# Vision state-space block with four-direction selective scan and normalised attention

A Trainium2 kernel in raw Bass, and a series of changes to it. Each change is traced through the code, then its result is given.

For each of `NB` = 8 images the engines run four phases, `front`, `scan_phase`, `back` and `attention`, over one large SBUF tensor `area` whose regions are reused from phase to phase, with `ps` as the PSUM buffer. The scan phase walks four directions `k`, six chunks of 384 positions and 16 states: GpSimd forms `dbu` and carries the state in `hst`, the vector engine scans into `hb` and multiplies into `hc`, the tensor engine supplies the B and C rows, and the scalar engine evaluates activations. Ordering between engines is by hand-written semaphores, most with thresholds computed from `b`, `g`, `g16` or `g48`, some with a starting credit given by `sem_inc`. At the end of each phase the tensor, vector, scalar and GpSimd engines drain, add one to `phase` and wait for all four. Before the batch loop every engine waits on `prepared`, which the vector engine raises as it writes the constants.

## The inputs

The reference program's inputs, by name, type and shape:

~~~text
x: float32 [8, 192, 48, 48]
L0_conv_in_proj_w: float32 [768, 192]
L0_conv_conv_w: float32 [384, 1, 3, 3]
L0_conv_conv_b: float32 [384]
L0_conv_x_proj_w: float32 [4, 44, 384]
L0_conv_dt_w: float32 [4, 384, 12]
L0_conv_dt_b: float32 [4, 384]
L0_conv_A_logs: float32 [1536, 16]
L0_conv_Ds: float32 [1536]
L0_conv_ln_w: float32 [384]
L0_conv_ln_b: float32 [384]
L0_conv_out_proj_w: float32 [192, 384]
L1_conv_w_qkv: float32 [576, 192]
L1_conv_b_qkv: float32 [576]
L1_conv_w_dw: float32 [576, 1, 3, 3]
L1_conv_b_dw: float32 [576]
L1_conv_w_proj: float32 [192, 192]
L1_conv_b_proj: float32 [192]
L1_conv_temperature: float32 [4, 1, 1]
~~~

## The kernel

This version passes the check below. Parts that the changes do not touch are left out, as marked.

~~~python
from contextlib import ExitStack
import numpy as np
import concourse.bass as bass
from concourse import mybir
F32 = mybir.dt.float32
BF16 = mybir.dt.bfloat16
ALU = mybir.AluOpType
ACT = mybir.ActivationFunctionType
ds = bass.ds
NB, C, H, W = 8, 192, 48, 48
L = H * W
CP = 96
CT = C // CP
DI = 384
J = DI // 128
K, N, R = 4, 16, 12
CH = 8 * W
NC = L // CH
HP = H + 2
PAD = HP * HP
JC = J * CH
HEADS, HD = 4, 48
PAIRS = HEADS // 2
MT = L // 128
QC = 2 * CH
QT = 6
GN_OPS = 22
LN65536 = 16.0 * float(np.log(2.0))
U = 0
DTS = U + 2 * J * L
BC = DTS + L
Y = BC + K * L // 2
XS = Y + J * L
DEL, DU, DBU, HB, HC = (XS + 2 * i * JC for i in range(5))
BS = HC + 2 * JC
SCAN_END = BS + 2 * CH
XPAD = Y
X = XPAD + J * PAD + 4
XN = X + CT * L + 160
RES = XN + CT * L
Z = J * L
SQ = 0
Q = 0
KZ = Q + PAIRS * L
V = KZ + HEADS * L
VT = V + PAIRS * L
XP2 = VT + MT * PAIRS * 128
XP2C = XN + CT * L + 8
PB = XN
AREA = XP2C + PAD + 4
assert XP2 + 2 * PAD <= X and SCAN_END <= AREA and RES + K * CH <= AREA
def build(nc, t, out, upto=4, dump=None):
    ctx = ExitStack()
    with ctx:
        def sb(name, shape, dt=F32):
            return ctx.enter_context(nc.sbuf_tensor(name, shape, dt))
        def sem(name):
            return ctx.enter_context(nc.semaphore(name))
        w_in = sb("w_in", [CP, CT, 2 * DI])
        w_xbc = sb("w_xbc", [128, J, K, 96])
        w_xdt = sb("w_xdt", [128, J, 2, 128])
        w_dt = sb("w_dt", [128, K, DI])
# ... lines 63 to 76 left out
        b_qkv = sb("b_qkv", [128, QT])
        w_dw = sb("w_dw", [128, QT, 9])
        b_dw = sb("b_dw", [128, QT])
        w_pr = sb("w_pr", [128, PAIRS, C])
        b_pr = sb("b_pr", [CP, CT])
        t_q = sb("t_q", [128, PAIRS])
        t_all = sb("t_all", [128, HEADS])
        t_neg = sb("t_neg", [128, HEADS])
        hones = sb("hones", [128, 128])
        hind = sb("hind", [128, 2])
        ssel = sb("ssel", [128, 2])
        eps5 = sb("eps5", [128, 1])
        ones = sb("ones", [128, 1])
        ln_shift = sb("ln_shift", [128, 1])
        hst = sb("hst", [128, N, J])
        gst = sb("gst", [CP, CT, 6, 6])
        gmv = sb("gmv", [CP, CT, 2])
        gdm = sb("gdm", [CP, CT])
        gd2 = sb("gd2", [CP, CT])
        gq = sb("gq", [CP, CT])
        gmean = sb("gmean", [CP, CT])
        gstd = sb("gstd", [CP, CT])
        grs = sb("grs", [CP, 2, CT])
        gnb = sb("gnb", [CP, 2, CT])
        kn = sb("kn", [128, PAIRS, 2 * MT])
        ksc = sb("ksc", [128, PAIRS, 2 * MT])
        area = sb("area", [128, AREA])
        ps = ctx.enter_context(nc.psum_tensor("ps", [128, 8, 512], F32))
        def ar(off, n, p0=0, p1=128):
            return area[p0:p1, off:off + n]
        u_v = ar(U, 2 * J * L).rearrange("p (o j l) -> p o j l", o=2, j=J)
        dts = ar(DTS, L)
        bc = area[0:96, BC:BC + K * L // 2].bitcast(BF16).rearrange("p (k l) -> p k l", k=K)
        y_v = ar(Y, J * L).rearrange("p (j l) -> p j l", j=J)
        dlt = ar(DEL, 2 * JC).rearrange("p (b j l) -> p b j l", b=2, j=J)
        du = ar(DU, 2 * JC).rearrange("p (b j l) -> p b j l", b=2, j=J)
        dbu = ar(DBU, 2 * JC).rearrange("p (b j l) -> p b j l", b=2, j=J)
        hb = ar(HB, 2 * JC).rearrange("p (b j l) -> p b j l", b=2, j=J)
        hc = ar(HC, 2 * JC).rearrange("p (b j l) -> p b j l", b=2, j=J)
        bs = ar(BS, 2 * CH).rearrange("p (b l) -> p b l", b=2)
        xpad = ar(XPAD, J * PAD).rearrange("p (j h w) -> p j h w", j=J, h=HP)
        x_v = ar(X, CT * L, 0, CP).rearrange("p (t l) -> p t l", t=CT)
        xn = ar(XN, CT * L, 0, CP).rearrange("p (t l) -> p t l", t=CT)
        res = ar(RES, K * CH).rearrange("p (k l) -> p k l", k=K)
        z_v = ar(Z, J * L).rearrange("p (j l) -> p j l", j=J)
        sq_v = ar(SQ, J * L).rearrange("p (j l) -> p j l", j=J)
        q_v = ar(Q, PAIRS * L).rearrange("p (i l) -> p i l", i=PAIRS)
        kz = ar(KZ, HEADS * L).rearrange("p (i l) -> p i l", i=HEADS)
        v_v = ar(V, PAIRS * L).rearrange("p (i l) -> p i l", i=PAIRS)
        vt = ar(VT, MT * PAIRS * 128).rearrange("p (m i c) -> p m i c", m=MT, i=PAIRS)
        xp2 = [ar(o, PAD).rearrange("p (h w) -> p h w", h=HP) for o in (XP2, XP2 + PAD, XP2C)]
        pb = ar(PB, 4 * QC).rearrange("p (b l) -> p b l", b=4)
        sqq = [ar(XN, L), ar(XP2, L)]
        sqk = [ar(XN + L, L), ar(XP2 + PAD, L)]
        spread = ar(KZ, PAIRS * L).rearrange("p (i m c) -> p i m c", i=PAIRS, m=MT)
        consts = sem("consts")
        prepared = sem("prepared")
        exp_a = sem("exp_a")
        phase = sem("phase")
# ... lines 136 to 154 left out
        dbus = sem("dbus")
        carry = sem("carry")
        hcs = sem("hcs")
        ysum = sem("ysum")
        yev = sem("yev")
# ... lines 160 to 182 left out
        qn = sem("qn")
        kzs = sem("kzs")
        vt_mm = sem("vt_mm")
        vt_ev = sem("vt_ev")
# ... lines 187 to 206 left out
        def barrier(e, b, i):
            e.drain().then_inc(phase, 1)
            e.wait_ge(phase, b * 16 + 4 * (i + 1))
        def wait_stored(e, b):
            if upto >= 4:
                e.wait_ge(stored, b * 16 + 16)
        def walk(e, body):
            for k in range(K):
                last, nxt = ((k - 1, NC - 1) if k else None), ((k + 1, 0) if k < K - 1 else None)
                body(k, 0, 0, last, (k, 1))
                with e.Fori(0, 2) as cc:
                    c = e.snap(2 * cc)
                    body(k, c + 1, 1, (k, c), (k, c + 2))
                    body(k, c + 2, 0, (k, c + 1), (k, c + 3))
                body(k, NC - 1, 1, (k, NC - 2), nxt)
        def pos(k, c):
            return c * CH if k < 2 else (NC - 1) * CH - c * CH
        def rev(ap, k):
            return ap if k < 2 else ap[:, ::-1]
        ps3 = ps[:, 2:5, 0:CH]
        py3 = ps[:, 5:8, 0:CH]
        @block.sync
        def _(e):
            for dst, src in loads:
                e.dma_start(dst, src).then_inc(consts, 16)
            e.wait_ge(prepared, 8)
            with e.Fori(0, NB) as b:
                xb = t["x"][ds(b, 1)].rearrange("o (t p) l -> p (o t) l", p=CP)
                e.dma_start(x_v, xb).then_inc(x_in, 16)
                if upto >= 3:
                    e.wait_ge(phase, b * 16 + 8)
                    e.dma_start(x_v, xb).then_inc(x_in, 16)
                if upto >= 4:
                    e.wait_ge(x2s, b * 12 + 16)
                    e.dma_start(out[ds(b, 1)].rearrange("o (t p) l -> p (o t) l", p=CP), x_v).then_inc(stored, 16)
                    e.wait_ge(stored, b * 16 + 16)
                    e.wait_ge(phase, b * 16 + 16)
            if dump:
                e.wait_ge(phase, (NB - 1) * 16 + 4 * upto)
                e.dma_start(out, dump(area)).then_inc(stored, 16)
                e.wait_ge(stored, 16)
            else:
                e.wait_ge(stored, NB * 16)
        @block.tensor
        def _(e):
            e.wait_ge(consts, 16 * len(loads))
            e.wait_ge(prepared, 8)
            def group_sums(b, q):
                g = b * 2 + q
                e.wait_ge(gn_v, g * GN_OPS + 14)
                e.matmul(ps[0:CP, 7, 0:CT], gmat[:], gmv[:, :, 0], start=True, stop=True).then_inc(gn_p, 1)
                e.wait_ge(gn_v, g * GN_OPS + 18)
                e.matmul(ps[0:CP, 7, 8:8 + CT], gmat[:], gq[:], start=True, stop=True).then_inc(gn_p, 1)
            def front(b):
                group_sums(b, 0)
                e.wait_ge(gn_v, b * 2 * GN_OPS + GN_OPS)
                with e.Fori(0, 3) as cc:
                    for s in range(2):
                        for j in range(J):
# ... lines 266 to 285 left out
            def scan_phase(b):
                def delta_tile(k, c, j):
                    e.matmul(ps[:, 0, 0:CH], w_dt[:, k, j * 128:(j + 1) * 128], dts[:, ds(pos(k, c), CH)],
                             start=True, stop=True).then_inc(dp_mm, 1)
                def b_row(k, c, n):
                    e.matmul(ps[:, 0, 0:CH], sel[:, n], bc[:, k, ds(pos(k, c), CH)],
                             start=True, stop=True).then_inc(b_mm, 1)
                def c_row(k, c, n):
                    e.matmul(ps[:, 1, 0:CH], sel[:, N + n], bc[:, k, ds(pos(k, c), CH)],
                             start=True, stop=True).then_inc(c_mm, 1)
# ... lines 296 to 300 left out
                for n in range(4):
                    if n == 0:
                        e.wait_ge(dp_rd, b * 72 + 3)
                    else:
                        e.wait_ge(b_sb, b * 384 + n)
                    b_row(0, 0, n)
                def body(k, c, par, last, nxt):
                    g = e.snap(b * 24 + (c + k * NC))
                    g16, g3 = e.snap(g * 16), e.snap(g * 3)
                    for i in range(N):
                        e.wait_ge(hcs, g16 + (i + 2))
                        if i < N - 1 or nxt:
                            c_row(*((k, c, i + 1) if i < N - 1 else (*nxt, 0)))
                        if i == 0:
                            e.wait_ge(yev, g + 1)
# ... lines 316 to 318 left out
                        if i < N - 4 or nxt:
                            if nxt and i in (2, 4, 6):
                                e.wait_ge(dp_rd, g3 + (3 + i // 2))
                            else:
                                e.wait_ge(b_sb, g16 + (i + 4))
                            b_row(*((k, c, i + 4) if i < N - 4 else (*nxt, i + 4 - N)))
                        if nxt and i in (1, 3, 5):
                            e.wait_ge(b_sb, g16 + (i + 5))
                            delta_tile(*nxt, i // 2)
                walk(e, body)
# ... lines 329 to 363 left out
            def attention(b):
# ... lines 365 to 375 left out
                for p in range(PAIRS):
# ... lines 377 to 395 left out
                    e.wait_ge(qn, b * 12 + (6 * p + 6 + 2))
                    e.wait_ge(kzs, b * 4 + (2 * p + 2))
                    e.wait_ge(k_ac, b * 2 + (p + 1))
                    with e.Fori(0, 3) as c:
                        turn = e.snap(b * 6 + c + 3 * p)
                        base = e.snap(turn * 36)
                        def scores(w):
                            m, h = divmod(w, 2)
                            e.wait_ge(ex, base + (w + 1))
                            for s in range(2):
                                i = e.matmul(ps[:, 2 * (w % 3) + s, 0:CH], kz[:, 2 * p + h, m * 128:(m + 1) * 128],
                                             q_v[:, p, ds(c * QC + s * CH, CH)], start=True, stop=True)
                            i.then_inc(s_mm, 1)
                        def values(w):
                            m, h = divmod(w, 2)
                            e.wait_ge(ex, base + (w + 4))
                            if w == 0:
                                e.wait_ge(o_ev, turn + 1)
                            for s in range(2):
                                i = e.matmul(ps[64 * h:64 * h + 64, 6 + s, 0:CH], vt[:, m, p, 64 * h:64 * h + 64],
                                             pb[:, w % 4, s * CH:(s + 1) * CH], start=m == 0, stop=m == MT - 1)
                            i.then_inc(pv, 1)
# ... lines 418 to 445 left out
                            e.wait_ge(x2s, b * 12 + cc * 4 + (2 * s + h + 1))
                            for p in range(PAIRS):
                                m = e.matmul(ps[0:CP, 2 + 2 * s + h, 0:CH], w_pr[:, p, h * CP:(h + 1) * CP],
                                             q_v[:, p, ds(cc * 2 * CH + s * CH, CH)], start=p == 0, stop=p == PAIRS - 1)
                            m.then_inc(p_mm, 1)
            with e.Fori(0, NB) as b:
                for i, f in enumerate((front, scan_phase, back, attention)[:upto]):
                    f(b)
                    barrier(e, b, i)
                wait_stored(e, b)
        @block.vector
        def _(e):
            e.memset(ones[:], 1.0).then_inc(prepared, 1)
            e.memset(eps5[:], 1e-5).then_inc(prepared, 1)
            e.memset(ln_shift[:], 0.5 * LN65536).then_inc(prepared, 1)
            e.wait_ge(consts, 16 * len(loads))
            e.tensor_copy(sel[:].rearrange("p n m -> p (n m)"), area[0:96, 0:2 * N * 128]).then_inc(prepared, 1)
            e.scalar_tensor_tensor(out=t_neg[:], in0=t_all[:], scalar=-1.0, in1=t_all[:],
                                   op0=ALU.mult, op1=ALU.min).then_inc(prepared, 1)
            e.tensor_tensor(d_sum[:], d_skip[:, :, 0:2], d_skip[:, :, 2:4], ALU.add).then_inc(prepared, 1)
            e.wait_ge(prepared, 6)
            e.tensor_tensor(d_sum[:, :, 0], d_sum[:, :, 0], d_sum[:, :, 1], ALU.add).then_inc(prepared, 1)
            e.wait_ge(exp_a, 1)
            e.tensor_scalar(a_neg[:], a_neg[:], -1.0, None, ALU.mult).then_inc(prepared, 1)
            for s, v in ((xp_sp, 12), (scan, 3), (hcs, 1), (yev, 1), (cen, 2), (x1s, 4), (x2s, 4), (qn, 2), (nrm, 10)):
                e.sem_inc(s, v)
            e.wait_ge(prepared, 8)
            def groupnorm(b, q):
                g = e.snap((b * 2 + q) * GN_OPS)
                for k in range(CT):
                    for i in range(6):
                        e.bn_stats(gst[:, k, i], x_v[:, k, i * CH:(i + 1) * CH]).then_inc(gn_v, 1)
                e.wait_ge(gn_v, g + 12)
                for k in range(CT):
                    e.bn_aggr(gmv[:, k], gst[:, k].rearrange("p a c -> p (a c)")).then_inc(gn_v, 1)
                e.wait_ge(gn_v, g + 14)
                e.wait_ge(gn_p, b * 4 + (2 * q + 1))
                e.tensor_tensor(gdm[:], gmv[:, :, 0], ps[0:CP, 7, 0:CT], ALU.subtract).then_inc(gn_v, 1)
                e.tensor_copy(gmean[:], ps[0:CP, 7, 0:CT]).then_inc(gn_v, 1)
                e.wait_ge(gn_v, g + 16)
                e.tensor_tensor(gd2[:], gdm[:], gdm[:], ALU.mult).then_inc(gn_v, 1)
                e.wait_ge(gn_v, g + 17)
                e.tensor_tensor(gq[:], gd2[:], gmv[:, :, 1], ALU.add).then_inc(gn_v, 1)
                e.wait_ge(gn_a, b * 2 + (q + 1))
                e.reciprocal(grs[:, q], gstd[:]).then_inc(gn_v, 1)
                e.wait_ge(gn_v, g + 19)
                e.scalar_tensor_tensor(out=gnb[:, q], in0=gmean[:], scalar=-1.0, in1=grs[:, q],
                                       op0=ALU.mult, op1=ALU.mult).then_inc(gn_v, 1)
                e.wait_ge(gn_v, g + 20)
                normalise(q, gn_v)
            def normalise(q, done):
                for k in range(CT):
                    e.tensor_scalar(xn[:, k], x_v[:, k], grs[:, q, k:k + 1], gnb[:, q, k:k + 1],
                                    ALU.mult, ALU.add).then_inc(done, 1)
            def front(b):
                e.wait_ge(x_in, b * (32 if upto >= 3 else 16) + 16)
                groupnorm(b, 0)
                e.wait_ge(in_ev, b * 18 + 24)
                e.wait_ge(pad0, b + 1)
                for tap in range(9):
                    dy, dx = divmod(tap, 3)
                    for j in range(J):
                        acc = u_v[:, 0, j].rearrange("p (h w) -> p h w", h=H)
                        src = xpad[:, j, dy:dy + H, dx:dx + W]
                        if tap == 0:
                            e.tensor_scalar(acc, src, w_cv[:, j, 0:1], b_cv[:, j:j + 1],
                                            ALU.mult, ALU.add).then_inc(conv, 1)
                        else:
                            e.wait_ge(conv, b * 27 + (3 * tap - 2 + j))
                            e.scalar_tensor_tensor(out=acc, in0=src, scalar=w_cv[:, j, tap:tap + 1], in1=acc,
                                                   op0=ALU.mult, op1=ALU.add).then_inc(conv, 1)
                with e.Fori(0, NC) as c:
                    s = e.snap(b * 72 + c * 12)
# ... lines 519 to 526 left out
            def scan_phase(b):
                def delta(g, par, k, c, v):
                    e.wait_ge(dp_a, g * 9 + 9)
                    e.tensor_tensor(dlt[:, par], dlt[:, par], du[:, par], ALU.add).then_inc(dp_v, 1)
                    e.wait_ge(dp_v, v + 1)
                    e.tensor_tensor(du[:, par], dlt[:, par], u_v[:, k % 2, :, ds(pos(k, c), CH)], ALU.mult)\
                        .then_inc(dp_v, 1)
                def add_y(k, c):
                    if k == 0:
                        for j in range(J):
                            m = e.scalar_tensor_tensor(out=y_v[:, j, ds(pos(k, c), CH)], in0=u_v[:, 0, j, ds(pos(k, c), CH)],
                                                       scalar=d_sum[:, j, 0:1], in1=ps[:, 5 + j, 0:CH],
                                                       op0=ALU.mult, op1=ALU.add)
                    elif k % 2 == 0:
                        o = y_v[:, :, ds(pos(k, c), CH)]
                        m = e.tensor_tensor(o, o, py3, ALU.add)
                    else:
                        w0 = c * 8 if k < 2 else (NC - 1) * 8 - c * 8
                        o = y_v.rearrange("p j (h w) -> p j w h", h=H)[:, :, ds(w0, 8), :]
                        m = e.tensor_tensor(o, o, py3.rearrange("p j (w h) -> p j w h", w=8), ALU.add)
                    m.then_inc(yev, 1)
                g0 = e.snap(b * 24)
                delta(g0, 0, 0, 0, e.snap(g0 * 2))
                def body(k, c, par, last, nxt):
                    g = e.snap(b * 24 + (c + k * NC))
                    g16, g48 = e.snap(g * 16), e.snap(g * 48)
                    for i in range(N):
                        e.wait_ge(dbus, g16 + (2 + i + 1))
                        e.wait_ge(carry, g16 + (i + 1))
                        e.wait_ge(carry, g16 + (i + 15))
                        e.wait_ge(hcs, g16 + i)
                        for j in range(J):
                            e.wait_ge(da, g48 + (3 * i + j + 1))
                            e.tensor_tensor_scan(rev(hb[:, i % 2, j], k), rev(ps[:, 2 + j, 0:CH], k),
                                                 rev(dbu[:, i % 2, j], k), hst[:, i, j:j + 1],
                                                 ALU.mult, ALU.add).then_inc(scan, 1)
                        if i == 0 and last:
                            e.wait_ge(ysum, g16 + 2)
                            e.wait_ge(yev, g)
                            add_y(*last)
                        if i >= 1:
                            times_c(g16, g48, i - 1)
                        if nxt and i == 12:
                            delta(g + 1, 1 - par, *nxt, g * 2 + 2)
                    times_c(g16, g48, N - 1)
                def times_c(g16, g48, i):
                    e.wait_ge(scan, g48 + (3 + 3 * i + 3))
                    e.wait_ge(c_mm, g16 + (i + 1))
                    e.wait_ge(ysum, g16 + (i + 1))
                    e.tensor_tensor(hc[:, i % 2], hb[:, i % 2], ps[:, 1:2, 0:CH].broadcast_to([128, J, CH]),
                                    ALU.mult).then_inc(hcs, 1)
                walk(e, body)
                e.wait_ge(ysum, b * 384 + 384 + 2)
                e.wait_ge(yev, b * 24 + 24)
                add_y(K - 1, NC - 1)
            def back(b):
                n0 = e.snap(b * 32)
                e.wait_ge(x_in, b * 32 + 32)
                normalise(0, nrm)
                with e.Fori(0, 3) as cc:
                    for s in range(2):
                        o = y_v[:, :, ds(cc * 2 * CH + s * CH, CH)]
                        e.wait_ge(mu_mm, b * 6 + cc * 2 + (s + 1))
                        e.tensor_tensor(o, o, ps[:, 6 + s:7 + s, 0:CH].broadcast_to([128, J, CH]),
                                        ALU.subtract).then_inc(cen, 1)
                e.wait_ge(z_ge, b * 18 + 24)
                with e.Fori(0, 3) as cc:
                    for s in range(2):
# ... lines 595 to 598 left out
                        e.wait_ge(cen, b * 6 + 8)
                        e.tensor_tensor(o, o, ps[:, s:s + 1, 0:CH].broadcast_to([128, J, CH]), ALU.mult).then_inc(nrm, 1)
                        e.wait_ge(nrm, k + 1)
                        for j in range(J):
                            e.tensor_scalar(o[:, j], o[:, j], ln_w[:, j:j + 1], ln_b[:, j:j + 1],
                                            ALU.mult, ALU.add).then_inc(nrm, 1)
                        e.wait_ge(nrm, k + 4)
                        e.tensor_tensor(o, o, zz, ALU.mult).then_inc(nrm, 1)
                with e.Fori(0, 3) as cc:
                    for s in range(2):
# ... lines 609 to 612 left out
            def attention(b):
# ... lines 614 to 616 left out
                def conv_tile(i):
                    p, kind = divmod(i, 3)
                    e.wait_ge(qk_ev, b * 36 + (6 * i + 6 + 2))
                    dst = (q_v[:, p], kz[:, 2 * p], v_v[:, p])[kind].rearrange("p (h w) -> p h w", h=H)
                    for tap in range(9):
                        dy, dx = divmod(tap, 3)
                        for half in range(2):
# ... lines 624 to 626 left out
                            if tap == 0:
                                e.tensor_scalar(acc, src, w_dw[:, i, 0:1], b_dw[:, i:i + 1],
                                                ALU.mult, ALU.add).then_inc(cv2, 1)
                            else:
                                e.wait_ge(cv2, b * 108 + (18 * i + 2 * tap - 1 + half))
                                e.scalar_tensor_tensor(out=acc, in0=src, scalar=w_dw[:, i, tap:tap + 1], in1=acc,
                                                       op0=ALU.mult, op1=ALU.add).then_inc(cv2, 1)
                def norms(p):
                    for c in range(NC):
                        e.wait_ge(n_mm, b * 14 + (7 * p + c + 1))
                        e.tensor_scalar(ps[:, c % 2, 0:CH], ps[:, c % 2, 0:CH], 1e-24, None, ALU.max).then_inc(n_cl, 1)
                        if c:
                            scale_q(p, c - 1)
                    scale_q(p, NC - 1)
                    e.wait_ge(k_ac, b * 2 + (p + 1))
                    e.tensor_scalar(kn[:, p], kn[:, p], 1e-12, None, ALU.max).then_inc(k_v, 1)
                    e.wait_ge(k_v, b * 4 + (2 * p + 1))
                    e.reciprocal(ksc[:, p], kn[:, p]).then_inc(k_v, 1)
                def scale_q(p, c):
                    o = q_v[:, p, c * CH:(c + 1) * CH]
                    e.wait_ge(n_ac, b * 24 + (12 * p + 2 * c + 2))
                    e.scalar_tensor_tensor(out=o, in0=o, scalar=t_q[:, p:p + 1], in1=ps[:, c % 2, 0:CH],
                                           op0=ALU.mult, op1=ALU.mult).then_inc(qn, 1)
                for p in range(PAIRS):
                    for i in range(3 * p, 3 * p + 3):
# ... lines 652 to 654 left out
                for p in range(PAIRS):
# ... lines 656 to 658 left out
                    e.tensor_copy(spread[:, p].rearrange("p m (h c) -> p (m h) c", h=2),
                                  kn[:, p].rearrange("p (m c) -> p m c", c=1).broadcast_to([128, 2 * MT, 64]))\
                        .then_inc(r_v, 1)
                for p in range(PAIRS):
                    for g in range(5):
# ... lines 664 to 666 left out
                        e.wait_ge(r_mm, b * 12 + (q + 3))
                        e.tensor_tensor(o, o, ps[:, 2 + q % 2, 0:n], ALU.mult).then_inc(on, 1)
                with e.Fori(0, 3) as cc:
                    for s in range(2):
# ... lines 671 to 674 left out
                                                   in1=xo, op0=ALU.add, op1=ALU.add).then_inc(x2s, 1)
            with e.Fori(0, NB) as b:
                for i, f in enumerate((front, scan_phase, back, attention)[:upto]):
                    f(b)
                    barrier(e, b, i)
                wait_stored(e, b)
        @block.scalar
        def _(e):
            e.wait_ge(consts, 16 * len(loads))
            e.activation(a_neg[:], a_neg[:], ACT.Exp).then_inc(exp_a, 1)
            for s, v in ((in_ev, 6), (xp_ev, 5), (z_ge, 6), (qk_ev, 2), (ex, 3), (o_ev, 1)):
                e.sem_inc(s, v)
            e.wait_ge(prepared, 8)
            def group_std(b, q):
                e.wait_ge(gn_p, b * 4 + (2 * q + 2))
                e.activation(gstd[:], ps[0:CP, 7, 8:8 + CT], ACT.Sqrt, bias=eps5[0:CP]).then_inc(gn_a, 1)
            def front(b):
                group_std(b, 0)
                with e.Fori(0, 3) as cc:
                    for s in range(2):
                        for j in range(J):
                            e.wait_ge(in_mm, b * 18 + cc * 6 + (3 * s + j + 1))
                            e.activation(xpad[:, j, ds(cc * 16 + (8 * s + 1), 8), 1:1 + W],
                                         ps[:, 3 * s + j, 0:CH].rearrange("p (h w) -> p h w", w=W),
                                         ACT.Copy).then_inc(in_ev, 1)
# ... lines 700 to 712 left out
            def scan_phase(b):
                def read_delta(g, par, k, j):
                    e.wait_ge(dp_mm, g * 3 + (j + 1))
                    e.activation(du[:, par, j], ps[:, 0, 0:CH], ACT.Abs, bias=b_dt[:, j, k:k + 1]).then_inc(dp_a, 1)
                    e.activation(dlt[:, par, j], ps[:, 0, 0:CH], ACT.Relu, bias=b_dt[:, j, k:k + 1]).then_inc(dp_rd, 1)
                def log1p_exp(g, par, j):
                    e.wait_ge(dp_a, g * 9 + (3 * j + 1))
                    e.activation(du[:, par, j], du[:, par, j], ACT.Exp, scale=-1.0).then_inc(dp_a, 1)
                    e.wait_ge(dp_a, g * 9 + (3 * j + 2))
                    e.activation(du[:, par, j], du[:, par, j], ACT.Ln, bias=1.0).then_inc(dp_a, 1)
                def b_copy(g16, n):
                    e.wait_ge(b_mm, g16 + (n + 1))
                    e.wait_ge(dbus, g16 + (n + 1))
                    e.activation(bs[:, n % 2], ps[:, 0, 0:CH], ACT.Copy).then_inc(b_sb, 1)
                g0 = e.snap(b * 24)
# ... lines 728 to 733 left out
                def body(k, c, par, last, nxt):
                    g = e.snap(b * 24 + (c + k * NC))
                    g16, g48 = e.snap(g * 16), e.snap(g * 48)
                    e.wait_ge(dp_v, g * 2 + 1)
                    for i in range(N):
# ... lines 739 to 742 left out
                        if i < N - 2 or nxt:
                            b_copy(g16, i + 2)
                        if nxt and i in (3, 5, 7):
                            if i == 3:
                                e.wait_ge(dbus, g16 + 2)
                            read_delta(g + 1, 1 - par, nxt[0], (i - 3) // 2)
                        if nxt and i in (4, 6, 8):
# ... lines 750 to 769 left out
            def attention(b):
# ... lines 771 to 780 left out
                for p in range(PAIRS):
                    e.wait_ge(cv2, b * 108 + (54 * p + 18))
                    e.activation(sqq[p], q_v[:, p], ACT.Square).then_inc(qsq, 1)
                    e.wait_ge(cv2, b * 108 + (54 * p + 36))
                    e.activation(sqk[p], kz[:, 2 * p], ACT.Square).then_inc(qsq, 1)
                    for g in range(5):
                        n = (min(4 * g + 4, MT) - 4 * g) * 128
# ... lines 788 to 811 left out
                        e.activation(q_v[:, p, ds(c * QC, QC)].rearrange("p (s l) -> p s l", s=2),
                                     ps[:, 6:8, 0:CH], ACT.Copy).then_inc(o_ev, 1)
            with e.Fori(0, NB) as b:
                for i, f in enumerate((front, scan_phase, back, attention)[:upto]):
                    f(b)
                    barrier(e, b, i)
                wait_stored(e, b)
        @block.gpsimd
        def _(e):
            e.memset(hst[:], 0.0).then_inc(carry, 16)
            for s, v in ((dbus, 2), (ysum, 2), (pv, 4)):
                e.sem_inc(s, v)
            e.wait_ge(prepared, 8)
            def clear_border(v):
                e.memset(v[..., 0:1, :], 0.0)
                e.memset(v[..., HP - 1:HP, :], 0.0)
                e.memset(v[..., 1:HP - 1, 0:1], 0.0)
                return e.memset(v[..., 1:HP - 1, HP - 1:HP], 0.0)
            def front(b):
                clear_border(xpad).then_inc(pad0, 1)
            def scan_phase(b):
                g0 = e.snap(b * 24)
                g016 = e.snap(b * 384)
                e.wait_ge(dp_v, g0 * 2 + 2)
                for q in range(2):
                    e.wait_ge(b_sb, g016 + (q + 1))
                    e.tensor_tensor(dbu[:, q % 2], du[:, 0], bs[:, q % 2:q % 2 + 1].broadcast_to([128, J, CH]),
                                    ALU.mult).then_inc(dbus, 1)
                def body(k, c, par, last, nxt):
                    g = e.snap(b * 24 + (c + k * NC))
                    g16, g48 = e.snap(g * 16), e.snap(g * 48)
                    for i in range(N):
                        e.wait_ge(scan, g48 + (3 * i + 6))
                        if isinstance(c, int) and c == NC - 1:
                            e.memset(hst[:, i], 0.0).then_inc(carry, 1)
                        else:
                            e.tensor_tensor(hst[:, i], hb[:, i % 2, :, CH - 1 if k < 2 else 0], ones[:].broadcast_to([128, J]),
                                            ALU.mult).then_inc(carry, 1)
                        if i < N - 2 or nxt:
                            if i == N - 2:
                                e.wait_ge(dp_v, g * 2 + 4)
                            e.wait_ge(b_sb, g16 + (i + 3))
                            e.tensor_tensor(dbu[:, i % 2], du[:, par if i < N - 2 else 1 - par],
                                            bs[:, i % 2:i % 2 + 1].broadcast_to([128, J, CH]), ALU.mult).then_inc(dbus, 1)
                walk(e, body)
            def back(b):
                pass
            def attention(b):
                for v in xp2:
                    clear_border(v)
                for p in range(PAIRS):
                    m = e.memset(kz[0:64, 2 * p + 1], 0.0)
                m.then_inc(kclr, 1)
                for p in range(PAIRS):
                    e.wait_ge(cv2, b * 108 + (54 * p + 36))
                    e.tensor_tensor(kz[64:128, 2 * p + 1], kz[64:128, 2 * p], ones[64:128, :].broadcast_to([64, L]),
                                    ALU.mult).then_inc(kzs, 1)
                    e.wait_ge(kzs, b * 4 + (2 * p + 1))
                    e.wait_ge(qsq, b * 4 + (2 * p + 2))
                    e.memset(kz[64:128, 2 * p], 0.0).then_inc(kzs, 1)
            with e.Fori(0, NB) as b:
                for i, f in enumerate((front, scan_phase, back, attention)[:upto]):
                    f(b)
                    barrier(e, b, i)
                wait_stored(e, b)
    return nc
def layouts(i):
    f = np.float32
    def col(a):
        return np.ascontiguousarray(np.moveaxis(a.reshape(J, 128, *a.shape[1:]), 0, 1))
    def heads(a, fill=0.0):
        o = np.full((QT * 128,) + a.shape[1:], fill, f)
        for s in range(3):
            for h in range(HEADS):
                at = ((h // 2) * 3 + s) * 128 + 64 * (h % 2)
                o[at:at + HD] = a[s * C + h * HD:s * C + (h + 1) * HD]
        return o
# ... lines 889 to 902 left out
    w_pr = np.zeros((PAIRS, 128, C), f)
    t_q = np.ones((128, PAIRS), f)
    temp = i["L1_conv_temperature"].reshape(HEADS)
    hones, hind, ssel = np.zeros((128, 128), f), np.zeros((128, 2), f), np.zeros((128, 2), f)
# ... lines 907 to 914 left out
    return {
# ... lines 916 to 929 left out
        "b_pr": i["L1_conv_b_proj"].reshape(CT, CP).T, "t_q": t_q,
        "t_all": np.broadcast_to(temp, (128, HEADS)), "hones": hones, "hind": hind, "ssel": ssel,
        "sel": sel.reshape(96, 2 * N * 128),
    }
def kernel(**inputs):
# ... lines 935 to 938 left out
    for name, a in layouts({k: np.asarray(v) for k, v in inputs.items()}).items():
        a = np.ascontiguousarray(a)
        arrays[f"in_{name}"] = a
        t[name] = nc.dram_tensor(f"in_{name}", a.shape, F32, kind="ExternalInput").ap()
    out = nc.dram_tensor("out", (NB, C, L), F32, kind="ExternalOutput").ap()
# ... lines 944 to 947 left out
~~~

## The check

Each version is built for the chip and then run in the instruction-level simulator with its race detector on. The run must end, and the outputs must be finite and agree with the reference within bounds. A version can fail by a data race (a PSUM bank conflict among them), a semaphore race, a deadlock, NaN or inf, wrong values, a read of memory that it has not written, or a refusal by the build. The simulator fills memory that was never written with NaN and refuses most reads of bytes that still belong to an earlier tile.

## Change 1, to the kernel above

This one passes the check and is taken as given; a later change starts from it.

~~~diff
--- before.py
+++ after.py
@@ -845,8 +845,7 @@
                         if isinstance(c, int) and c == NC - 1:
                             e.memset(hst[:, i], 0.0).then_inc(carry, 1)
                         else:
-                            e.tensor_tensor(hst[:, i], hb[:, i % 2, :, CH - 1 if k < 2 else 0], ones[:].broadcast_to([128, J]),
-                                            ALU.mult).then_inc(carry, 1)
+                            e.tensor_copy(hst[:, i], hb[:, i % 2, :, CH - 1 if k < 2 else 0]).then_inc(carry, 1)
                         if i < N - 2 or nxt:
                             if i == N - 2:
                                 e.wait_ge(dp_v, g * 2 + 4)
@@ -864,8 +863,7 @@
                 m.then_inc(kclr, 1)
                 for p in range(PAIRS):
                     e.wait_ge(cv2, b * 108 + (54 * p + 36))
-                    e.tensor_tensor(kz[64:128, 2 * p + 1], kz[64:128, 2 * p], ones[64:128, :].broadcast_to([64, L]),
-                                    ALU.mult).then_inc(kzs, 1)
+                    e.tensor_copy(kz[64:128, 2 * p + 1], kz[64:128, 2 * p]).then_inc(kzs, 1)
                     e.wait_ge(kzs, b * 4 + (2 * p + 1))
                     e.wait_ge(qsq, b * 4 + (2 * p + 2))
                     e.memset(kz[64:128, 2 * p], 0.0).then_inc(kzs, 1)
~~~

## Change 2, on top of change 1

This one passes the check and is taken as given; a later change starts from it.

~~~diff
--- before.py
+++ after.py
@@ -86,7 +86,6 @@
         hind = sb("hind", [128, 2])
         ssel = sb("ssel", [128, 2])
         eps5 = sb("eps5", [128, 1])
-        ones = sb("ones", [128, 1])
         ln_shift = sb("ln_shift", [128, 1])
         hst = sb("hst", [128, N, J])
         gst = sb("gst", [CP, CT, 6, 6])
@@ -229,7 +228,7 @@
         def _(e):
             for dst, src in loads:
                 e.dma_start(dst, src).then_inc(consts, 16)
-            e.wait_ge(prepared, 8)
+            e.wait_ge(prepared, 7)
             with e.Fori(0, NB) as b:
                 xb = t["x"][ds(b, 1)].rearrange("o (t p) l -> p (o t) l", p=CP)
                 e.dma_start(x_v, xb).then_inc(x_in, 16)
@@ -250,7 +249,7 @@
         @block.tensor
         def _(e):
             e.wait_ge(consts, 16 * len(loads))
-            e.wait_ge(prepared, 8)
+            e.wait_ge(prepared, 7)
             def group_sums(b, q):
                 g = b * 2 + q
                 e.wait_ge(gn_v, g * GN_OPS + 14)
@@ -455,7 +454,6 @@
                 wait_stored(e, b)
         @block.vector
         def _(e):
-            e.memset(ones[:], 1.0).then_inc(prepared, 1)
             e.memset(eps5[:], 1e-5).then_inc(prepared, 1)
             e.memset(ln_shift[:], 0.5 * LN65536).then_inc(prepared, 1)
             e.wait_ge(consts, 16 * len(loads))
@@ -463,13 +461,13 @@
             e.scalar_tensor_tensor(out=t_neg[:], in0=t_all[:], scalar=-1.0, in1=t_all[:],
                                    op0=ALU.mult, op1=ALU.min).then_inc(prepared, 1)
             e.tensor_tensor(d_sum[:], d_skip[:, :, 0:2], d_skip[:, :, 2:4], ALU.add).then_inc(prepared, 1)
-            e.wait_ge(prepared, 6)
+            e.wait_ge(prepared, 5)
             e.tensor_tensor(d_sum[:, :, 0], d_sum[:, :, 0], d_sum[:, :, 1], ALU.add).then_inc(prepared, 1)
             e.wait_ge(exp_a, 1)
             e.tensor_scalar(a_neg[:], a_neg[:], -1.0, None, ALU.mult).then_inc(prepared, 1)
             for s, v in ((xp_sp, 12), (scan, 3), (hcs, 1), (yev, 1), (cen, 2), (x1s, 4), (x2s, 4), (qn, 2), (nrm, 10)):
                 e.sem_inc(s, v)
-            e.wait_ge(prepared, 8)
+            e.wait_ge(prepared, 7)
             def groupnorm(b, q):
                 g = e.snap((b * 2 + q) * GN_OPS)
                 for k in range(CT):
@@ -684,7 +682,7 @@
             e.activation(a_neg[:], a_neg[:], ACT.Exp).then_inc(exp_a, 1)
             for s, v in ((in_ev, 6), (xp_ev, 5), (z_ge, 6), (qk_ev, 2), (ex, 3), (o_ev, 1)):
                 e.sem_inc(s, v)
-            e.wait_ge(prepared, 8)
+            e.wait_ge(prepared, 7)
             def group_std(b, q):
                 e.wait_ge(gn_p, b * 4 + (2 * q + 2))
                 e.activation(gstd[:], ps[0:CP, 7, 8:8 + CT], ACT.Sqrt, bias=eps5[0:CP]).then_inc(gn_a, 1)
@@ -821,7 +819,7 @@
             e.memset(hst[:], 0.0).then_inc(carry, 16)
             for s, v in ((dbus, 2), (ysum, 2), (pv, 4)):
                 e.sem_inc(s, v)
-            e.wait_ge(prepared, 8)
+            e.wait_ge(prepared, 7)
             def clear_border(v):
                 e.memset(v[..., 0:1, :], 0.0)
                 e.memset(v[..., HP - 1:HP, :], 0.0)
~~~

## Change 3, to the kernel above

~~~diff
--- before.py
+++ after.py
@@ -684,7 +684,7 @@
             e.activation(a_neg[:], a_neg[:], ACT.Exp).then_inc(exp_a, 1)
             for s, v in ((in_ev, 6), (xp_ev, 5), (z_ge, 6), (qk_ev, 2), (ex, 3), (o_ev, 1)):
                 e.sem_inc(s, v)
-            e.wait_ge(prepared, 8)
+            e.wait_ge(prepared, 7)
             def group_std(b, q):
                 e.wait_ge(gn_p, b * 4 + (2 * q + 2))
                 e.activation(gstd[:], ps[0:CP, 7, 8:8 + CT], ACT.Sqrt, bias=eps5[0:CP]).then_inc(gn_a, 1)
~~~

The scalar engine's start-up wait on `prepared` is lowered from 8 to 7, while the vector engine still makes eight increments. Two things are to be checked: whether the constants that the scalar engine reads first, such as `eps5`, are written before that wait passes, and whether every later scalar read of `a_neg` is ordered after the vector engine's negation, by this wait or through `gn_v` and `gn_p`.

The vector engine's eight increments of `prepared` are `ones`, `eps5`, `ln_shift`, `sel`, `t_neg`, two `d_sum` additions and the negation of `a_neg`. Six of them precede `e.wait_ge(prepared, 6)`; the second `d_sum` addition and the negation follow it. A seventh increment can only come from behind that wait, when all six earlier writes have completed. A scalar wait for 7 therefore still implies that `eps5` and `ln_shift` are written.

The negation may be outstanding when the scalar engine passes. Its first instruction after that is the `Sqrt` in `group_std(b, 0)`, which waits for `gn_p` at 2. The second `gn_p` increment is the matmul on `gq`, issued after `gn_v` reaches 18, and every `gn_v` increment comes from `groupnorm`, behind the vector engine's own `e.wait_ge(prepared, 8)`. That wait includes the negation. Since `group_std` opens `front` in the first batch, every later scalar read of `a_neg` is ordered behind it through `gn_v` and `gn_p`.

Verdict: it passes the check.

Result: the version passed the check.

## Change 4, on top of change 2

~~~diff
--- before.py
+++ after.py
@@ -467,7 +467,7 @@
             e.tensor_scalar(a_neg[:], a_neg[:], -1.0, None, ALU.mult).then_inc(prepared, 1)
             for s, v in ((xp_sp, 12), (scan, 3), (hcs, 1), (yev, 1), (cen, 2), (x1s, 4), (x2s, 4), (qn, 2), (nrm, 10)):
                 e.sem_inc(s, v)
-            e.wait_ge(prepared, 7)
+            e.wait_ge(prepared, 8)
             def groupnorm(b, q):
                 g = e.snap((b * 2 + q) * GN_OPS)
                 for k in range(CT):
~~~

The vector engine's wait on `prepared` before the batch loop is raised from 7 to 8, with the other engines' waits left at 7. Two things are to be checked: whether the increments of `prepared` that can happen before this wait add up to 8, and whether `groupnorm` is reached so that its `gn_v` increments satisfy the tensor engine's waits in `group_sums`.

Ahead of the raised wait the vector engine makes these increments of `prepared`: `eps5`, `ln_shift`, `sel`, `t_neg`, the first `d_sum` addition, the second, and the negation of `a_neg`. That is seven, one each. No printed line of another engine adds to `prepared`, and its name is not in any `sem_inc` list. The count stops at 7, so `e.wait_ge(prepared, 8)` on the vector engine never passes.

`groupnorm` stands behind that wait, so none of its 12 `bn_stats` and 2 `bn_aggr` runs and `gn_v` stays at 0. The tensor engine passes its own wait for 7 and stops in `group_sums`, where the first matmul needs `gn_v` at 14. `gn_p` stays at 0, so the scalar engine stops in `group_std`, which needs 2. GpSimd clears the border of `xpad`, adds its one to `phase` and waits for 4. The sync engine has loaded `x_v` and waits for `phase` at 8. Each of them needs the vector engine, and nothing is left to raise `prepared`: a deadlock.

Verdict: it deadlocks.

Result: the version deadlocked.

~~~text
DeadlockException: Deadlock detected!
simulate(): machine quiescent with 10 timeline(s) still parked — deadlock:
  The program has branches, so an instruction said to be still to come may never run.
  Core 0: DVE is stuck at I-4866 (RegisterMove, just before kernel.py:475): prepared (Sem101) is 7 and must be >= 8. Everything found on this core that adds to it has run; DVE I-4854 (TensorScalarPtr, kernel.py:467) is the last in program order.
  Core 0: PL is stuck at I-22156 (FusedRegOps, just before kernel.py:836): phase (Sem103) is 1 and must be >= 4. ACT I-13020 (Drain, just before kernel.py:714) would add 1, but comes 55 instructions after I-12843, where ACT is stuck; 15 more instructions would add to it.
[cut]
~~~

## Change 5, to the kernel above

~~~diff
--- before.py
+++ after.py
@@ -31,8 +31,9 @@
 BC = DTS + L
 Y = BC + K * L // 2
 XS = Y + J * L
-DEL, DU, DBU, HB, HC = (XS + 2 * i * JC for i in range(5))
-BS = HC + 2 * JC
+DEL, DU, DBU, HC, HB = (XS + 2 * i * JC for i in range(5))
+NH = 4
+BS = HB + NH * JC
 SCAN_END = BS + 2 * CH
 XPAD = Y
 X = XPAD + J * PAD + 4
@@ -47,7 +48,7 @@
 XP2 = VT + MT * PAIRS * 128
 XP2C = XN + CT * L + 8
 PB = XN
-AREA = XP2C + PAD + 4
+AREA = max(XP2C + PAD + 4, SCAN_END)
 assert XP2 + 2 * PAD <= X and SCAN_END <= AREA and RES + K * CH <= AREA
 def build(nc, t, out, upto=4, dump=None):
     ctx = ExitStack()
@@ -111,7 +112,7 @@
         dlt = ar(DEL, 2 * JC).rearrange("p (b j l) -> p b j l", b=2, j=J)
         du = ar(DU, 2 * JC).rearrange("p (b j l) -> p b j l", b=2, j=J)
         dbu = ar(DBU, 2 * JC).rearrange("p (b j l) -> p b j l", b=2, j=J)
-        hb = ar(HB, 2 * JC).rearrange("p (b j l) -> p b j l", b=2, j=J)
+        hb = ar(HB, NH * JC).rearrange("p (b j l) -> p b j l", b=NH, j=J)
         hc = ar(HC, 2 * JC).rearrange("p (b j l) -> p b j l", b=2, j=J)
         bs = ar(BS, 2 * CH).rearrange("p (b l) -> p b l", b=2)
         xpad = ar(XPAD, J * PAD).rearrange("p (j h w) -> p j h w", j=J, h=HP)
@@ -553,11 +554,12 @@
                     for i in range(N):
                         e.wait_ge(dbus, g16 + (2 + i + 1))
                         e.wait_ge(carry, g16 + (i + 1))
-                        e.wait_ge(carry, g16 + (i + 15))
-                        e.wait_ge(hcs, g16 + i)
+                        e.wait_ge(carry, g16 + (i + 13))
+                        if i >= 2:
+                            e.wait_ge(hcs, g16 + (i - 2))
                         for j in range(J):
                             e.wait_ge(da, g48 + (3 * i + j + 1))
-                            e.tensor_tensor_scan(rev(hb[:, i % 2, j], k), rev(ps[:, 2 + j, 0:CH], k),
+                            e.tensor_tensor_scan(rev(hb[:, i % NH, j], k), rev(ps[:, 2 + j, 0:CH], k),
                                                  rev(dbu[:, i % 2, j], k), hst[:, i, j:j + 1],
                                                  ALU.mult, ALU.add).then_inc(scan, 1)
                         if i == 0 and last:
@@ -573,7 +575,7 @@
                     e.wait_ge(scan, g48 + (3 + 3 * i + 3))
                     e.wait_ge(c_mm, g16 + (i + 1))
                     e.wait_ge(ysum, g16 + (i + 1))
-                    e.tensor_tensor(hc[:, i % 2], hb[:, i % 2], ps[:, 1:2, 0:CH].broadcast_to([128, J, CH]),
+                    e.tensor_tensor(hc[:, i % 2], hb[:, i % NH], ps[:, 1:2, 0:CH].broadcast_to([128, J, CH]),
                                     ALU.mult).then_inc(hcs, 1)
                 walk(e, body)
                 e.wait_ge(ysum, b * 384 + 384 + 2)
~~~

The buffer `hb` grows from two slots to `NH = 4`, `HB` moves after `HC`, `AREA` may grow, and the vector scan's waits on `carry` and `hcs` are loosened. Two things are to be checked: whether the loosened waits, with none on `hcs` for `i < 2`, keep each slot until its readers finish, and whether every reader of `hb`, on every engine, indexes the slot that the scan wrote.

With four slots, state `i` overwrites state `i - 4`. `carry` starts at 16, so `g16 + (i + 13)` means copies through state `i - 4` are done. `hcs` starts at 1, so `g16 + (i - 2)` means `times_c` of state `i - 4` is done. For `i` of 0 and 1 the previous chunk's last `times_c` waited on `c_mm` for `c_row` 15, which the tensor engine issues once `hcs` shows state 14 multiplied; that covers states 12 and 13. The loosened waits hold.

The scan writes `hb[:, i % NH, j]` and `times_c` reads `hb[:, i % NH]`. The other printed reader is GpSimd, whose unchanged line fills `hst[:, i]` from `hb[:, i % 2, :, CH - 1 if k < 2 else 0]`. State 2 is written to slot 2, but its carry is read from slot 0, which only states 0, 4, 8 and 12 ever occupy. Likewise states 3, 6, 7, 10, 11, 14 and 15 read another state's column. At all five inner chunk boundaries of each direction, eight of the 16 states continue from a wrong initial value, so `y_v` and the output are wrong.

Verdict: it gives wrong values.

Result: the version gave wrong values.

~~~text
output 0 (8, 192, 48, 48): relative error 5.780e-02 (under 2e-2 is asked for); farthest at (4, 191, 29, 11): 2.321916341781616 for 1.2241960763931274
~~~
